# A change to a kernel

A Trainium2 kernel in raw Bass. Each change is traced through the code before it is run; then its result is given, and at the end why.

## The inputs

From the reference program:

~~~python
kernel_name = 'mk_flamingo_gated_d1_seqx_r4_3ad7b4'
~~~

The reference program's inputs, by name, type and shape:

~~~text
x: float32 [32, 100, 256]
ctx_1024: float32 [32, 361, 256]
mask_BxSxS2_bf1: bool [32, 100, 361]
g_xattn: float32 [1]
g_ffn: float32 [1]
L0_xattn_Wq: float32 [256, 256]
L0_xattn_bq: float32 [256]
L0_xattn_Wk: float32 [256, 256]
L0_xattn_bk: float32 [256]
L0_xattn_Wv: float32 [256, 256]
L0_xattn_bv: float32 [256]
L0_xattn_Wo: float32 [256, 256]
L0_xattn_bo: float32 [256]
L0_ffn_q_w: float32 [1024, 256]
L0_ffn_k_w: float32 [1024, 256]
L0_ffn_v_w: float32 [64, 256, 128]
L0_ffn_o_w: float32 [64, 128, 256]
L0_ffn_sel_v_w: float32 [64, 256]
L0_ffn_sel_o_w: float32 [64, 256]
L0_ffn_route_scale: float32 [1]
~~~

## The kernel

This version passes the check below. Parts that the changes do not touch are left out, as marked.

~~~python
from contextlib import ExitStack
import concourse.bass as bass
from concourse import mybir
F32 = mybir.dt.float32
F16 = mybir.dt.float16
U8 = mybir.dt.uint8
I32 = mybir.dt.int32
ALU = mybir.AluOpType
ACT = mybir.ActivationFunctionType
AX = mybir.AxisListType.X
NB, SQ, SK, D = 32, 100, 361, 256
T = NB * SQ
P = 128
NT = T // P
DC = D // P
XH, XD = 16, 16
XG = P // XD
KC = 3
CLOSE = 4
HEAD = (0, 2, 4, 6, 1, 3, 5, 7, 8, 10, 12, 14, 9, 11, 13, 15)
KW = -(-SK // KC)
SKP = KC * KW
KL = SK - (KC - 1) * KW
H, E, PD = 8, 8, 128
# ... lines 25 to 31 left out
def at_least(eng, sem, value):
    if not isinstance(value, int) or value > 0:
        eng.wait_ge(sem, value)
def pass_wait(eng, passed):
    eng.sem_inc(passed, 1)
class Batch:
    def __init__(self, n, par, half):
        self.n, self.par, self.half = n, par, half
    def next(self):
        return Batch(self.n + 1, 1 - self.par, self.half + self.par)
    def before(self):
        return Batch(self.n - 1, 1 - self.par, self.half - (1 - self.par))
def fixed(n):
    return Batch(n, n % 2, n // 2)
def batches(eng, body, tail=4):
    body(fixed(0))
    body(fixed(1))
    with eng.Fori(1, (NB - tail) // 2) as i:
        body(Batch(2 * i, 0, i))
        body(Batch(2 * i + 1, 1, i))
    for n in range(NB - tail, NB):
        body(fixed(n))
def is_first(b):
    return isinstance(b.n, int) and b.n == 0
def is_last(b):
    return isinstance(b.n, int) and b.n == NB - 1
# ... lines 58 to 61 left out
def later(b, n):
    if isinstance(b.n, int) and b.n + n >= NB:
        return None
    for _ in range(n):
        b = b.next()
    return b
class Store:
# ... lines 69 to 72 left out
    def psum(self, name, shape):
        return self.ctx.enter_context(self.nc.psum_tensor(name, shape, F32))
# ... lines 75 to 110 left out
def stage_queries(nc, k, sems, cross, big, x, g_xattn, g_ffn, wq_t, bq, ctx_t, weights, biases, q_parts):
    with ExitStack() as ctx:
        m, held = Store(nc, ctx), Store(nc, sems)
        xt = big[:, 0:NT * D].rearrange("p (t d) -> p t d", d=D)
        xnt = m.sbuf("q_xnt", [P, DC, T])
        wq = m.sbuf("q_wq", [P, DC, D])
# ... lines 117 to 122 left out
        pt = m.psum("q_pt", [P, 2, 512])
        pq = m.psum("q_pq", [P, 4, 512])
# ... lines 125 to 140 left out
        def tiles_beside(n):
            g = next(g for g in range(GROUPS) if n in units(g))
# ... lines 143 to 184 left out
        def gpsimd(pool):
# ... lines 186 to 190 left out
            pool.memset(cross.qst[:, :, :, :], 0.0).then_inc(s_zero, 1)
# ... lines 192 to 241 left out
        def scalar(act, between):
            def root(g):
                cut = slice(TILES * g, TILES * (g + 1))
                act.wait_ge(s_step, 6 * g + 1)
                act.activation(std[:, cut], mv[:, cut, 1], ACT.Sqrt).then_inc(s_std, 1)
            def copy_turned(t):
                act.wait_ge(s_t, t + 1)
                act.activation(xnt[:, :, t * P:(t + 1) * P],
                               pt[:, t % 2, 0:DC * P].rearrange("p (c n) -> p c n", c=DC),
                               ACT.Copy).then_inc(s_xnt, 1)
            root(0)
            for t in tiles(0):
                copy_turned(t)
            root(1)
            act.wait_ge(s_w, 32)
            for g in range(GROUPS):
                for n in units(g):
                    c, w = n % DC, n // DC
                    if n == 5:
                        root(3)
                    act.wait_ge(s_q, n + 1)
                    act.activation(qhi[:, c, w * NW:(w + 1) * NW], pq[:, n % 4, 0:NW],
                                   ACT.Identity, bias=bqc[:, c:c + 1]).then_inc(s_hi, 1)
                    between(CROSS_AT.get(n, -1))
                    for t in tiles_beside(n):
                        if t == 9:
                            root(2)
                        copy_turned(t)
                if g == GROUPS - 3:
                    root(g + 2)
                    act.wait_ge(s_g, 32)
                    act.activation(k.tanh_g[:, :], k.tanh_g[:, :], ACT.Tanh).then_inc(s_tanh, 1)
        def tensor(pe, between):
            def turn(t):
                pe.wait_ge(s_xn, t + 1)
                at_least(pe, s_xnt, t - 1)
                for c in range(DC):
                    last = pe.transpose(pt[:, t % 2, c * P:(c + 1) * P],
                                        xt[:, t, c * P:(c + 1) * P], k.ident[:, :])
                last.then_inc(s_t, 1)
            pe.wait_ge(s_id, 2)
            for t in tiles(0):
                turn(t)
            for g in range(GROUPS):
                if g == 0:
                    pe.wait_ge(s_w, 32)
                pe.wait_ge(s_xnt, TILES * (g + 1))
                for n in units(g):
                    c, w = n % DC, n // DC
                    at_least(pe, s_lo, n - 3)
                    for kc in range(DC):
                        last = pe.matmul(pq[:, n % 4, 0:NW], wq[:, kc, c * P:(c + 1) * P],
                                         xnt[:, kc, w * NW:(w + 1) * NW],
                                         start=kc == 0, stop=kc == DC - 1)
                    last.then_inc(s_q, 1)
                    between(CROSS_AT.get(n, -1))
                    for t in tiles_beside(n):
                        turn(t)
        programs = Programs()
        programs.sync, programs.gpsimd = sync, gpsimd
        programs.vector, programs.scalar, programs.tensor = vector, scalar, tensor
        programs.s_weights, programs.s_split, programs.s_tanh = s_cw, s_clo, s_tanh
        programs.s_zero, programs.s_stored = s_zero, s_out
        return programs
def stage_cross(nc, k, sems, queries, cross, f, x, ctx_t, mask, q_parts, k_parts, big, mv, x1, sel_t, q_t, k_t):
# ... lines 307 to 312 stand in the diff
        if lag <= i < XH + lag:
            work(b, i - lag)
        elif i < lag and not is_first(b):
            work(b.before(), i - lag + XH)
    with ExitStack() as ctx:
        m, held = Store(nc, ctx), Store(nc, sems)
        wo, bkc, bvc, bor = cross.w[:, 2, :, :], cross.bkc, cross.bvc, cross.bor
        whi, wlo, ctxb, ctxh, ctxl = cross.whi, cross.wlo, cross.ctxb, cross.ctxh, cross.ctxl
        qst, vz, ex = cross.qst, cross.vz, cross.ex
        ones, bvb, tgbo, khi, klo = cross.ones, cross.bvb, cross.tgbo, cross.khi, cross.klo
        kst, mraw, mbias, xb, xbias = cross.kst, cross.mraw, cross.mbias, cross.xb, cross.xbias
        x1b = big[0:SQ, :].rearrange("p (b d) -> p b d", d=D)
        st, smv = m.sbuf("c_st", [SQ, 6]), m.sbuf("c_smv", [SQ, 2, 2])
        sm = m.sbuf("c_sm", [SQ, 4, SK])
        nmax = m.sbuf("c_nmax", [SQ, 4])
        ext = m.sbuf("c_ext", [KW, RING, KC * SQ])
        den = m.sbuf("c_den", [SQ, 2, XH])
        rden = m.sbuf("c_rden", [SQ, XH])
        rdx = m.sbuf("c_rdx", [SQ, XH, XD])
        rt = m.sbuf("c_rt", [P, DC * SQ])
# ... lines 333 to 341 stand in the diff
            held.sems(f"c_s_{n}", 2) for n in ("ctx", "kwh", "kwl", "kst", "qst", "mask", "x", "st"))
        s_k, s_khi, s_klo, s_v, s_vz, s_mb, s_xb = (
            held.sem(f"c_s_{n}") for n in ("k", "khi", "klo", "v", "vz", "mb", "xb"))
        s_s, s_sm, s_ex, s_t, s_extd, s_exta, s_pv = (
            held.sem(f"c_s_{n}") for n in ("s", "sm", "ex", "tr", "extd", "exta", "pv"))
        s_pass_dve, s_pass_pool, s_pass_sp = (held.sem(f"c_s_pass_{n}") for n in ("dve", "pool", "sp"))
        s_bn, s_mv, s_kept, s_xr, s_xc = (held.sem(f"c_s_{n}") for n in ("bn", "mv", "kept", "xr", "xc"))
        def leaves(b):
            return isinstance(b.n, int) and b.n >= NB - 2
        def x1_at(b):
            return x1b[:, b.n, :] if leaves(b) else x1s[:, b.par, :]
        def moments_at(b):
            return mv[0:SQ, b.par, :] if leaves(b) else smv[:, b.par, :]
        s_ch, s_cl = held.sem("c_s_ch"), held.sem("c_s_cl")
        s_rd, s_rdx, s_r, s_rt, s_an, s_o, s_x1 = (
            held.sem(f"c_s_{n}") for n in ("rd", "rdx", "r", "rt", "an", "o", "x1"))
        def wait_copy(eng, b, h):
            if h < 0:
                if is_first(b):
                    return
                b, h = b.before(), h + XH
            by_act = sum(j in ACT_COPIES for j in range(h + 1))
            if h in ACT_COPIES:
                eng.wait_ge(s_exta, len(ACT_COPIES) * b.n + by_act)
            else:
                eng.wait_ge(s_extd, (XH - len(ACT_COPIES)) * b.n + h + 1 - by_act)
        def sync_programs(sp):
            def load_ctx(b):
                at_least(sp, s_cl, b.n - 1)
                sp.dma_start(ctxb[:, b.par, :, :],
                             ctx_t[b.n, :, :].rearrange("(c p) s -> p c s", p=P)
                             ).then_inc(s_ctx[b.par], 16)
            def load_queries(b):
                at_least(sp, s_s, XH * (b.n - 1))
                for ab in range(2):
                    for r in range(4):
                        row = 64 * ab + XD * r
                        src = q_parts[r // 2, :, bass.ds(b.n * SQ, SQ)].rearrange(
                            "(j a d) q -> a d j q", a=2, d=XD)
                        sp.dma_start(qst[row:row + XD, b.par, ab::2, :], src[ab]).then_inc(s_qst[b.par], 16)
            def load_rest(b):
                at_least(sp, s_mb, b.n - 1)
                pass_wait(sp, s_pass_sp)
                sp.dma_start(mraw[:, b.par, :], mask[b.n, :, :]).then_inc(s_mask[b.par], 16)
                at_least(sp, s_xb, b.n - 1)
                sp.dma_start(xb[:, b.par, :], x[bass.ds(b.n * SQ, SQ), :]).then_inc(s_x[b.par], 16)
            def stack_keys(b):
                for part, done, src, landed in ((0, s_khi, khi, s_kwh), (1, s_klo, klo, s_kwl)):
                    sp.wait_ge(done, DC * (b.n + 1))
                    sp.dma_start(k_parts[b.par, :, part, :, :].rearrange("a p s -> p a s"),
                                 src[:, b.par, :, :]).then_inc(landed[b.par], 16)
                at_least(sp, s_s, XH * (b.n - 1))
                for landed in (s_kwh, s_kwl):
                    sp.wait_ge(landed[b.par], 16 * (b.half + 1))
                for ab in range(2):
                    src = k_parts[b.par, ab, :, :, :].rearrange("t (d j) s -> (t d) j s", d=XD)
                    for pair in range(2):
                        row = 64 * ab + 2 * XD * pair
                        sp.dma_start(kst[row:row + 2 * XD, b.par, :, :], src).then_inc(s_kst[b.par], 16)
            def store(b):
                sp.wait_ge(s_x1, b.n + 1)
                sp.dma_start(x1[bass.ds(b.n * SQ, SQ), :], x1_at(b)).then_inc(s_st[b.par], 16)
            def load_router(n):
# ... lines 405 to 425 left out
            def body(b):
                if not is_last(b):
                    n = b.next()
# ... lines 429 to 432 left out
                if has_two_before(b):
                    store(b.before().before())
# ... lines 435 to 448 left out
        def gpsimd(pool):
            def split(b):
                pool.wait_ge(s_ctx[b.par], 16 * (b.half + 1))
                at_least(pool, s_v, KC * (b.n - 1))
# ... lines 453 to 460 left out
            def widen_mask(b):
                pool.wait_ge(s_mask[b.par], 16 * (b.half + 1))
                at_least(pool, s_sm, XH * (b.n - 1))
                pass_wait(pool, s_pass_pool)
                pool.tensor_scalar(mbias[:, b.par, :], mraw[:, b.par, :], BIG, -BIG,
                                   ALU.mult, ALU.add).then_inc(s_mb, 1)
            def bias_x(b):
                pool.wait_ge(s_x[b.par], 16 * (b.half + 1))
                at_least(pool, s_x1, b.n - 1)
                pool.tensor_tensor(xbias[:, b.par, :], xb[:, b.par, :], tgbo[0:SQ, :],
                                   ALU.add).then_inc(s_xb, 1)
            def spread(b):
                pool.wait_ge(s_rd, b.n + 1)
                at_least(pool, s_r, b.n)
                pass_wait(pool, s_pass_pool)
                pool.tensor_copy(rdx[:, :, :], rden[:, :].unsqueeze(2).broadcast_to([SQ, XH, XD])
                                 ).then_inc(s_rdx, 1)
            def normalize_pair(b):
# ... lines 479 to 481 left out
                for n in (b, b.next()):
                    pool.tensor_scalar(xt[:, n.par, :], x1s[:, n.par, :], smv[:, n.par, 0:1],
                                       k.roots.root[:, n.par:n.par + 1], ALU.subtract, ALU.mult
                                       ).then_inc(s_kept, 1)
                for n in (b, b.next()):
                    pool.wait_ge(s_kept, n.n + 3)
                    pool.tensor_copy(x1b[:, n.n, :], xt[:, n.par, :]).then_inc(s_xc, 1)
            PARTS = 4
            PART = H * PD // PARTS
            def split_selector():
                pool.wait_ge(f.s_sel, 16)
                pool.tensor_scalar(f.shi[:, :, :], f.sst[:, :, :], WS, None, ALU.mult).then_inc(f.s_high, 1)
                pool.wait_ge(f.s_high, 1)
                pool.tensor_scalar(f.sst[:, :, :], f.sst[:, :, :], WS, None, ALU.mult).then_inc(f.s_scaled, 1)
                pool.wait_ge(f.s_scaled, 1)
                pool.tensor_tensor(f.slo[:, :, :], f.sst[:, :, :], f.shi[:, :, :],
                                   ALU.subtract).then_inc(f.s_low, 1)
            def split_router(n):
                w, part = divmod(n, PARTS)
                src = f.wst[:, w, :, part * PART:(part + 1) * PART]
                cut = slice(w * H * PD + part * PART, w * H * PD + (part + 1) * PART)
                pool.wait_ge(f.s_loaded[n // 2], 16)
                pool.tensor_scalar(f.qkhi[:, :, cut], src, WS, None, ALU.mult).then_inc(f.s_high, 1)
                pool.wait_ge(f.s_high, n + 2)
                pool.tensor_scalar(src, src, WS, None, ALU.mult).then_inc(f.s_scaled, 1)
                pool.wait_ge(f.s_scaled, n + 2)
                pool.tensor_tensor(f.qklo[:, :, cut], src, f.qkhi[:, :, cut],
                                   ALU.subtract).then_inc(f.s_low, 1)
            def body(b):
                if not is_first(b):
                    spread(b.before())
                bias_x(b)
                if has_three_before(b) and b.par:
                    normalize_pair(b.before().before().before())
                if later(b, 1):
                    widen_mask(later(b, 1))
                if later(b, 3):
                    split(later(b, 3))
                if isinstance(b.n, int) and b.n == NB - TAIL + 1:
                    split_selector()
                if isinstance(b.n, int) and 0 <= b.n - NB + TAIL - 2 < 2 * PARTS:
                    split_router(b.n - NB + TAIL - 2)
            pool.sem_inc(s_kept, 2)
            pool.memset(k.roots.one_half[:, :], 1.5).then_inc(s_pass_pool, 1)
            widen_mask(fixed(0))
            split(fixed(2))
            pool.wait_ge(s_tg, 1)
            batches(pool, body, TAIL)
            spread(fixed(NB - 1))
        def vector_programs(dve):
            def bias_values():
                dve.memset(ones[:, :], 1.0).then_inc(s_one, 1)
                dve.wait_ge(s_one, 1)
                dve.wait_ge(queries.s_weights, 48)
                for c in range(DC):
                    dve.tensor_scalar(bvb[:, c, :], ones[:, :], bvc[:, c:c + 1], None,
                                      ALU.mult).then_inc(s_bvb, 1)
            def key_lo(b, c):
                dve.wait_ge(s_khi, DC * b.n + c + 1)
                at_least(dve, s_kwl[b.par], 16 * b.half)
                dve.scalar_tensor_tensor(out=klo[:, b.par, c, :], in0=p_p[:, c, 0:SK],
                                         scalar=bkc[:, c:c + 1], in1=khi[:, b.par, c, :],
                                         op0=ALU.add, op1=ALU.subtract).then_inc(s_klo, 1)
            def masked(b, h):
                if h == 0:
                    dve.wait_ge(s_mb, b.n + 1)
                dve.wait_ge(s_s, XH * b.n + h + 1)
# ... lines 549 to 555 stand in the diff
                if h in ACT_COPIES:
                    return
                dve.wait_ge(s_t, XH * b.n + h + 1)
                at_least(dve, s_pv, XH * b.n + h + 1 - RING)
                dve.tensor_copy(ext[:, h % RING, :], p_t[0:KW, h % 2, 0:KC * SQ]).then_inc(s_extd, 1)
            def invert(b):
                dve.wait_ge(s_ex, XH * (b.n + 1))
                at_least(dve, s_rdx, b.n)
                dve.reciprocal(rden[:, :], den[:, b.par, :]).then_inc(s_rd, 1)
            def normalize(b):
# ... lines 566 to 572 stand in the diff
                if not leaves(b):
# ... lines 574 to 580 stand in the diff
                dve.wait_ge(s_x1, b.n + 1)
                at_least(dve, s_mv, b.n)
                pass_wait(dve, s_pass_dve)
                dve.bn_stats(st[:, :], x1_at(b)).then_inc(s_bn, 1)
            def mean_var(b):
                dve.wait_ge(s_bn, b.n + 1)
                if not leaves(b):
                    dve.wait_ge(s_kept, b.n + 1)
                pass_wait(dve, s_pass_dve)
                dve.bn_aggr(moments_at(b), st[:, :]).then_inc(s_mv, 1)
            def start(n):
                if n in (0, 3):
                    for c in range(DC):
                        key_lo(fixed(n // 3), c)
                elif n == 4:
                    bias_values()
                elif n == 6:
                    dve.wait_ge(s_bo, 1)
                    dve.wait_ge(queries.s_tanh, 1)
                    dve.tensor_scalar(tgbo[:, :], p_p[:, 0, 0:D], k.tanh_g[:, 0:1], None,
                                      ALU.mult).then_inc(s_tg, 1)
            def tail(b, step):
                if step == 0:
                    residual(b)
                if step == 1:
                    moments(b)
                if step == 2:
                    mean_var(b)
            def body(b):
                for i in range(XH):
                    lagging(b, i, LAG_C, copy_ext)
                    masked(b, i)
                    if i in (3, 5) and later(b, 2):
# ... lines 614 to 630 stand in the diff
                moments(last)
                mean_var(last)
            return start, rest
        def scalar_programs(act):
            def key_hi(b, c):
                act.wait_ge(s_k, DC * b.n + c + 1)
                at_least(act, s_kwh[b.par], 16 * b.half)
                act.activation(khi[:, b.par, c, :], p_p[:, c, 0:SK], ACT.Identity,
                               bias=bkc[:, c:c + 1]).then_inc(s_khi, 1)
            def values(b, c):
                if c == 0:
                    at_least(act, s_pv, XH * (b.n - 1))
                act.wait_ge(s_v, KC * b.n + c + 1)
                rows = KW if c < KC - 1 else KL
                act.activation(vz[0:rows, b.par, c, :, 0:3:2, :],
                               p_p[0:rows, c % 2, 0:D].rearrange("p (j a d) -> p j a d", a=2, d=XD),
                               ACT.Copy, scale=1.0 / WS).then_inc(s_vz, 1)
            def exp(b, h):
                if h == 0:
                    at_least(act, s_rd, b.n - 1)
                act.wait_ge(s_sm, XH * b.n + h + 1)
                at_least(act, s_t, XH * b.n + h - 3)
                act.activation(ex[:, h % 4, 0:SK], sm[:, h % 4, :], ACT.Exp, scale=-1.0,
                               bias=nmax[:, h % 4:h % 4 + 1],
                               accum_out=den[:, b.par, HEAD[h]:HEAD[h] + 1]).then_inc(s_ex, 1)
# ... lines 656 to 662 stand in the diff
                        key_hi(fixed(n // 3), c)
                elif n == 1:
                    act.wait_ge(queries.s_zero, 2)
                    values(fixed(0), 0)
                    values(fixed(0), 1)
                elif n == 2:
                    values(fixed(0), 2)
            def copy_ext(b, h):
                if h not in ACT_COPIES:
                    return
                act.wait_ge(s_t, XH * b.n + h + 1)
                at_least(act, s_pv, XH * b.n + h + 1 - RING)
                act.activation(ext[:, h % RING, :], p_t[0:KW, h % 2, 0:KC * SQ], ACT.Copy
                               ).then_inc(s_exta, 1)
            def body(b):
                for i in range(XH):
                    lagging(b, i, LAG_E, copy_ext)
                    if i in (2, 4) and later(b, 2):
                        key_hi(later(b, 2), i // 4)
                    if i == 7 and not is_first(b):
                        copy_rt(b.before())
                    if i in (8, 11, 14) and not is_last(b):
                        values(b.next(), (8, 11, 14).index(i))
                    exp(b, i)
            def rest():
                act.wait_ge(queries.s_zero, 3)
                batches(act, body)
                last = fixed(NB - 1)
                for i in range(XH, XH + LAG_E):
                    lagging(last, i, LAG_E, copy_ext)
                copy_rt(last)
                act.wait_ge(s_rt, NB)
                act.activation(warm[:, :], rt[:, 0:1], ACT.Sigmoid)
            return start, rest
        def tensor_programs(pe):
            def keys(b, c, kc):
                if kc == 0:
                    if c == 0:
                        pe.wait_ge(s_cl, b.n + 1)
                    done = b.n if isinstance(b.n, int) and b.n < 2 else b.n - 1
                    at_least(pe, s_vz, KC * done - c)
                for i, (w, x) in enumerate(((whi, ctxh), (whi, ctxl), (wlo, ctxh))):
                    last = pe.matmul(p_p[:, c, 0:SK], w[:, 0, kc, c * P:(c + 1) * P],
                                     x[:, b.par, kc, :], start=kc == 0 and i == 0,
                                     stop=kc == DC - 1 and i == 2)
                if kc == DC - 1:
                    last.then_inc(s_k, 1)
            def values(b, c, kc):
                if kc == 0:
                    if c == KC - 1:
                        pe.wait_ge(s_vz, KC * b.n + 1)
                    elif is_last(b):
                        pe.wait_ge(s_vz, KC * b.n)
                    else:
                        keyed = b.n if is_first(b) else b.n + 1
                        pe.wait_ge(s_klo, DC * keyed + c + 1)
                rows = KW if c < KC - 1 else KL
                for i, (x, w) in enumerate(((ctxh, whi), (ctxh, wlo), (ctxl, whi))):
                    last = pe.matmul(p_p[0:rows, c % 2, 0:D], x[:, b.par, kc, c * KW:c * KW + rows],
                                     w[:, 1, kc, :], start=kc == 0 and i == 0,
                                     stop=kc == DC - 1 and i == 2)
                if kc == DC - 1:
                    last.then_inc(s_v, 1)
            def scores(b, h):
# ... lines 727 to 734 stand in the diff
                wait_copy(pe, b, h - 2)
                for c in range(KC):
                    last = pe.transpose(p_t[0:KW, h % 2, c * SQ:(c + 1) * SQ],
                                        ex[:, h % 4, c * KW:(c + 1) * KW], k.ident[0:SQ, 0:SQ])
                last.then_inc(s_t, 1)
            def attend(b, h):
                if h % CLOSE != CLOSE - 1:
                    return
# ... lines 743 to 749 stand in the diff
                    if copied:
                        wait_copy(pe, b, copied[-1])
                for c in range(KC):
                    for n in range(first, h + 1):
# ... lines 754 to 760 stand in the diff
                        if c == KC - 1:
# ... lines 762 to 776 stand in the diff
            def start(n):
                if n in (0, 3):
                    for m in range(DC * DC):
                        keys(fixed(n // 3), m // DC, m % DC)
                elif n == 1:
                    for m in range(2 * DC):
                        values(fixed(0), m // DC, m % DC)
                elif n == 2:
                    for m in range(DC):
                        values(fixed(0), 2, m)
                elif n == 5:
                    pe.wait_ge(s_bvb, DC)
                    pe.wait_ge(s_klo, 2 * DC)
                    pe.wait_ge(queries.s_weights, 48)
                    for c in range(DC):
                        pe.matmul(p_p[:, 0, 0:D], bvb[:, c, :], wo[:, c, :], start=c == 0, stop=False)
                    pe.matmul(p_p[:, 0, 0:D], ones[0:1, :], bor[:, :], start=False,
                              stop=True).then_inc(s_bo, 1)
# ... lines 795 to 810 stand in the diff
            def rest():
                pe.wait_ge(s_tg, 1)
                batches(pe, body)
                last = fixed(NB - 1)
                for i in range(XH, XH + LAG_A):
                    lagging(last, i, LAG_T, turn)
                    lagging(last, i, LAG_A, attend)
                turn_rden(last)
                for c in range(DC):
                    project(last, c)
            return start, rest
        programs = Programs()
        programs.sync, programs.gpsimd = sync_programs, gpsimd
        programs.vector, programs.scalar, programs.tensor = vector_programs, scalar_programs, tensor_programs
        return programs
class Programs:
    pass
def stage_attention_in(nc, queries, cross):
    with nc.Block() as block:
        @block.sync
        def _(sp):
            start, rest = cross.sync(sp)
            queries.sync(sp, start)
            rest()
        @block.gpsimd
        def _(pool):
            queries.gpsimd(pool)
            cross.gpsimd(pool)
        @block.vector
        def _(dve):
            start, rest = cross.vector(dve)
            queries.vector(dve, start)
            rest()
        @block.scalar
        def _(act):
            start, rest = cross.scalar(act)
            queries.scalar(act, start)
            rest()
        @block.tensor
        def _(pe):
            start, rest = cross.tensor(pe)
            queries.tensor(pe, start)
            rest()
def stage_experts_in(nc, k, sems, f, big, mv, v_t, rs, qk_out, v_out):
    with ExitStack() as ctx:
        m, held = Store(nc, ctx), Store(nc, sems)
        x1t = big[0:SQ, :].rearrange("p (b d) -> p b d", d=D)
        prob = big[:, 0:T].rearrange("p (g e) -> p g e", e=E)
        pick2 = big[:, T:2 * T].rearrange("p (g e) -> p g e", e=E)
        pick1 = k.gates[:, :].rearrange("p (g e) -> p g e", e=E)
        wst, qkhi, qklo, shi, slo = f.wst, f.qkhi, f.qklo, f.shi, f.slo
        m1, m2, top, tot = (m.sbuf(f"e_{n}", [P, NT * 2 * H]) for n in ("m1", "m2", "top", "tot"))
        order = m.sbuf("e_order", [P, E])
        rsb = m.sbuf("e_rs", [P, 1])
        VW = 2 * E * PD
        vw = m.sbuf("e_vw", [P, H // 2 * 2 * DC * VW], F16)
        vhalf = vw[:, :].rearrange("p (i w c n) -> p i w c n", i=H // 2, w=2, n=VW)
        xhi, xlo = (m.sbuf(f"e_x{n}", [P, DC, T], F16) for n in ("hi", "lo"))
        out = m.sbuf("e_out", [P, 2 * T])
        qko = out[:, :].rearrange("p (u t) -> p u t", u=2)
        vout = out[:, :].rearrange("p (t a d) -> p t a d", a=2, d=PD)
        acc = m.sbuf("e_acc", [P, 2, 2, PD])
        dsum = m.sbuf("e_dsum", [P, 2, PD])
        rest = big[:, 2 * T:2 * T + 12 * PD].rearrange("p (a e d) -> p a e d", a=2, d=PD)
        tmp, tsum = rest[:, :, 0:4, :], rest[:, :, 4:6, :]
        tsum1 = m.sbuf("e_tsum1", [P, 2, PD])
        p_t = m.psum("e_pt", [P, 4, 512])
        p_v = m.psum("e_pv", [P, 2, 2, 512])
# ... lines 879 to 1052 left out
        def scalar(act):
# ... lines 1054 to 1057 left out
            for t in range(NB):
                bank, tok = turned(t)
                act.wait_ge(s_t, t + 1)
                act.activation(xhi[:, :, tok], bank, ACT.Copy).then_inc(s_xhi, 1)
# ... lines 1062 to 1066 left out
            with act.Fori(0, H) as i:
                for u in range(2):
                    act.wait_ge(s_qo[u], 16 * i + 16)
                    for c in range(NC):
                        act.wait_ge(s_qk, NC * (2 * i + u) + c + 1)
                        act.activation(qko[:, u, c * NW:(c + 1) * NW], p_q[:, c % QF, 0:NW],
                                       ACT.Copy).then_inc(s_qe, 1)
            act.sem_inc(s_av, 8)
            def unit(i, t, hh):
# ... lines 1076 to 1078 left out
                for e in range(4):
                    gate = k.gates[:, bass.ds(t * P + 2 * E * i + E * hh + 4 + e, 1)]
                    act.activation(tmp[:, hh, e, :], p_v[:, hh, 1, e * PD:(e + 1) * PD], ACT.Copy,
# ... lines 1082 to 1090 left out
        def tensor(pe):
            def logits(t):
# ... lines 1093 to 1095 left out
                at_least(pe, s_p, t - QF + 1)
# ... lines 1097 to 1102 left out
            for t in range(NB):
                if t >= NB - 2:
                    pe.wait_ge(s_xn, t - NB + 3)
                at_least(pe, s_xlo, t - 3)
# ... lines 1107 to 1114 left out
            def project(u):
                for w in range(NC):
                    if isinstance(u, int) and u == 0 and w < QF:
                        pe.wait_ge(s_p, NT - QF + w + 1)
                    else:
                        pe.wait_ge(s_qe, NC * u + w + 1)
                    tok = slice(w * NW, (w + 1) * NW)
                    for n, (c, a, b) in enumerate((c, a, b) for c in range(DC)
                                                  for a, b in ((qkhi, xhi), (qkhi, xlo), (qklo, xhi))):
                        last = pe.matmul(p_q[:, w % QF, 0:NW], a[:, c, bass.ds(u * PD, PD)],
                                         b[:, c, tok], start=n == 0, stop=n == 3 * DC - 1)
                    last.then_inc(s_qk, 1)
            project(0)
            with pe.Fori(1, 2 * H) as u:
                project(u)
            pe.wait_ge(s_qe, QF + 2 * H * NC - 2)
            pe.wait_ge(s_vlo, H)
            def unit(i, t, hh):
# ... lines 1133 to 1135 left out
                for half in range(2):
# ... lines 1137 to 1140 left out
                    col = 2 * DC * VW * i + E * PD * hh + half * 512
                    for j, (c, a, w) in enumerate((c, a, w) for c in range(DC)
                                                  for a, w in ((xhi, 0), (xhi, 1), (xlo, 0))):
                        last = pe.matmul(p_v[:, hh, half, :], a[:, c, bass.ds(t * P, P)],
                                         vw[:, bass.ds(col + (w * DC + c) * VW, 512)],
# ... lines 1146 to 1161 left out
def stage_attention_out(nc, k, sems, experts, x1, qk, v, o_w, y):
# ... lines 1163 to 1166 left out
    TT = 3
    ACT_PAIRS = ((2,), (0, 3), (2,))
    DVE_PAIRS = tuple(tuple(q for q in range(4) if q not in a) for a in ACT_PAIRS)
# ... lines 1170 to 1173 left out
    PIECE = E * D // PIECES
    class Tile:
        def __init__(self, h, j, place, last=False):
# ... lines 1177 to 1221 left out
    with ExitStack() as ctx:
# ... lines 1223 to 1227 left out
        wst = m.sbuf("o_wst", [P, E * D])
        tmp = m.sbuf("o_tmp", [P, ACT_TURN, 2, D])
        chi, clo = (m.sbuf(f"a_c{n}", [P, 2 * T], F16) for n in ("hi", "lo"))
        whi, wlo = (m.sbuf(f"o_w{n}", [P, 2, E * D], F16) for n in ("hi", "lo"))
        main = m.sbuf("o_main", [P, NT, D])
        side = m.sbuf("o_side", [P, NT, D])
        p_s = m.psum("a_ps", [P, 2, 512])
        p_t, p_c = (m.psum(f"a_p{n}", [P, 512]) for n in "tc")
        p_y = m.psum("o_py", [P, 4, 2, D])
# ... lines 1237 to 1247 left out
        def load_qk(sp, b):
            h, tok = b.n // NGR, bass.ds(b.n % NGR * GC, GC)
            at_least(sp, s_s, b.n - 1)
# ... lines 1251 to 1253 left out
        def load_piece(sp, h, jj):
            sp.dma_start(wst[:, bass.ds(jj * PIECE, PIECE)],
                         o_w[:, bass.ds(h * E * D + jj * PIECE, PIECE)]).then_inc(s_w, 16)
# ... lines 1257 to 1261 left out
        def load_v(sp, b):
            h, tok = b.n // NGR, bass.ds(b.n % NGR * GC, GC)
            at_least(sp, s_c, b.n - 1)
# ... lines 1265 to 1267 left out
        def sync(sp, store_values):
# ... lines 1269 to 1272 left out
            def groups(h, jj, last=False):
                for u in range(2):
                    b = Batch(NGR * h + 2 * jj + u, u, NGR // 2 * h + jj)
                    if not (last and u == 1):
                        load_qk(sp, b.next())
# ... lines 1278 to 1353 left out
        def vector(dve, last_pair):
            dve.sem_inc(s_side, DVE_AHEAD)
            def maxima(b):
                dve.wait_ge(s_s, b.n + 1)
                dve.tensor_reduce(out=mx[:, b.par, :], in_=p_s[0:SQ, b.par, 0:GC].rearrange(
                    "p (i s) -> p i s", i=GB), axis=AX, op=ALU.max).then_inc(s_mx, 1)
                dve.wait_ge(s_mx, b.n + 1)
                at_least(dve, s_ex, b.n - 1)
                dve.tensor_scalar(mxs[:, b.par, :], mx[:, b.par, :], -SCALE, None,
                                  ALU.mult).then_inc(s_mxs, 1)
            def invert(b):
                dve.wait_ge(s_ex, b.n + 1)
                at_least(dve, s_n, b.n - 1)
                dve.reciprocal(rsum[:, b.par, :], sums[:, b.par, :]).then_inc(s_rs, 1)
            def copy_ext(b):
                dve.wait_ge(s_t, b.n + 1)
                at_least(dve, s_c, b.n)
                dve.tensor_copy(ext[:, :], p_t[0:SQ, 0:GC]).then_inc(s_ext, 1)
            def low(b, col):
                dve.wait_ge(s_hi, b.n + 1)
                dve.tensor_tensor(clo[:, col], p_c[:, 0:GC], chi[:, col],
# ... lines 1375 to 1388 left out
            def group(b, tiles):
                maxima(b)
                if not is_first(b):
                    copy_ext(b.before())
# ... lines 1393 to 1395 left out
                if not is_first(b):
                    low(b.before(), place(b.before()))
# ... lines 1398 to 1419 left out
        def scalar(act, last_pair):
            act.sem_inc(s_av, 2 * ACT_AHEAD)
            def exps(b):
                at_least(act, s_rs, b.n - 1)
                act.wait_ge(s_mxs, b.n + 1)
                at_least(act, s_t, b.n - 1)
                for i in range(GB):
                    cut = slice(i * SQ, (i + 1) * SQ)
                    last = act.activation(ex[:, b.par, cut], p_s[0:SQ, b.par, cut], ACT.Exp,
# ... lines 1429 to 1431 left out
            def high(b, col):
                act.wait_ge(s_c, b.n + 1)
                act.activation(chi[:, col], p_c[:, 0:GC], ACT.Copy).then_inc(s_hi, 1)
            def tile(h, buf, x):
                for r, q in enumerate(ACT_PAIRS[x.place]):
                    act.wait_ge(s_p, 4 * NT * h + 4 * x.t + q + 1)
                    if r == 0:
                        before = len(ACT_PAIRS[-1 if x.last else (x.place - 1) % TT])
                        act.wait_ge(s_pool, POOL_AHEAD + 2 * (x.act - before))
                    for j in range(2):
                        gate = k.gates[:, bass.ds(x.t * P + HE + h * E + 2 * q + j, 1)]
                        act.activation(tmp[:, slot(x, r), j, :], p_y[:, q, j, :], ACT.Copy,
                                       scale=gate).then_inc(s_av, 1)
            def group(b, tiles):
# ... lines 1446 to 1448 left out
                if not is_first(b):
                    high(b.before(), place(b.before()))
                for one in tiles[1:]:
                    one()
            def piece(h, buf, jj):
                act.wait_ge(s_w, 16 * (PIECES if isinstance(h, int) and h == 0 else PIECES * h + jj + 1))
                cut = bass.ds(jj * PIECE, PIECE)
                act.activation(whi[:, buf, cut], wst[:, cut], ACT.Copy, scale=WS).then_inc(s_whi, 1)
# ... lines 1457 to 1462 left out
        def tensor(pe, last_pair):
            def scores(b):
                pe.wait_ge(s_q[b.par], 16 * (b.half + 1))
                pe.wait_ge(s_k[b.par], 16 * (b.half + 1))
                at_least(pe, s_ex, b.n - 1)
                for i in range(GB):
                    cut = slice(i * SQ, (i + 1) * SQ)
                    last = pe.matmul(p_s[0:SQ, b.par, cut], qb[:, b.par, cut], kb[:, b.par, cut],
                                     start=True, stop=True)
                last.then_inc(s_s, 1)
            def turn(b):
                pe.wait_ge(s_n, b.n + 1)
                at_least(pe, s_ext, b.n)
# ... lines 1476 to 1479 left out
            def attend(b):
                pe.wait_ge(s_v[b.par], 16 * (b.half + 1))
                pe.wait_ge(s_ext, b.n + 1)
                at_least(pe, s_lo, b.n)
# ... lines 1484 to 1487 left out
            def tile(h, buf, x):
# ... lines 1489 to 1493 left out
                before = TT - 1 if x.place == 0 or x.last else x.place - 1
                for q in range(4):
                    if q in ACT_PAIRS[before]:
                        left = len(ACT_PAIRS[before]) - 1 - ACT_PAIRS[before].index(q)
                        pe.wait_ge(s_av, 2 * (ACT_AHEAD + x.act - left))
                    else:
                        left = len(DVE_PAIRS[before]) - 1 - DVE_PAIRS[before].index(q)
                        pe.wait_ge(s_side, DVE_AHEAD + x.dve - left)
                    cut = slice(2 * D * q, 2 * D * (q + 1))
# ... lines 1503 to 1507 left out
            def group(b, tiles, after_values=False):
                scores(b)
                if not is_first(b):
                    turn(b.before())
# ... lines 1512 to 1516 left out
                if not is_first(b):
                    attend(b.before())
# ... lines 1519 to 1561 left out
def cross_inputs(nc, ctx):
    c = Constants()
    m = Store(nc, ctx)
    c.w = m.sbuf("c_w", [P, 3, DC, D])
    c.bkc, c.bvc = m.sbuf("c_bk", [P, DC]), m.sbuf("c_bv", [P, DC])
    c.bor = m.sbuf("c_bo", [1, D])
    c.whi, c.wlo = (m.sbuf(f"c_w{n}", [P, 2, DC, D], F16) for n in ("hi", "lo"))
    c.ctxb = m.sbuf("c_ctx", [P, 2, DC, SK])
    c.ctxh, c.ctxl = (m.sbuf(f"c_ctx{n}", [P, 2, DC, SK], F16) for n in ("hi", "lo"))
    c.qst = m.sbuf("c_qst", [P, 2, XH, SQ], F16)
    c.vz = m.sbuf("c_v", [KW, 2, KC, XH // 2, 3, XD])
    c.ex = m.sbuf("c_ex", [SQ, 4, SKP])
    c.ones, c.bvb, c.tgbo = m.sbuf("c_ones", [P, P]), m.sbuf("c_bvb", [P, DC, P]), m.sbuf("c_tgbo", [P, D])
    c.khi, c.klo = (m.sbuf(f"c_k{n}", [P, 2, DC, SK], F16) for n in ("hi", "lo"))
    c.kst = m.sbuf("c_kst", [P, 2, XH // 2, SK], F16)
    c.mraw, c.mbias = m.sbuf("c_mraw", [SQ, 2, SK], U8), m.sbuf("c_mbias", [SQ, 2, SK])
    c.xb, c.xbias = m.sbuf("c_xb", [SQ, 2, D]), m.sbuf("c_xbias", [SQ, 2, D])
# ... lines 1579 to 1589 left out
def flamingo(nc, x, ctx_t, mask, g_xattn, g_ffn, wq, bq, wk, bk, wv, bv, wo, bo, sel, qw, kw, vw, ow, rs, y):
    def scratch(name, shape, dt=F32):
        return nc.dram_tensor(name, shape, dt, kind="Internal").ap()
    q_parts = scratch("q_parts", [2, D, T], F16)
    k_parts = scratch("k_parts", [2, DC, 2, P, SK], F16)
    x1 = scratch("x1", [T, D])
    qk = scratch("qk", [2 * H, PD, T])
    v = scratch("v", [T, H * PD])
    with ExitStack() as ctx, ExitStack() as sems:
        k = constants(nc, ctx)
        with ExitStack() as inner:
            m = Store(nc, inner)
            big = m.sbuf("big", [P, NB * D])
            mv = m.sbuf("x1_mv", [P, 2, 2])
            f = router_weights(nc, inner, sems)
            with ExitStack() as innermost, ExitStack() as own:
                c = cross_inputs(nc, innermost)
                queries = stage_queries(nc, k, own, c, big, x, g_xattn, g_ffn, wq, bq, ctx_t, (wk, wv, wo), (bk, bv, bo), q_parts)
# ... lines 1608 to 1612 left out
def kernel(**inputs):
# ... lines 1614 to 1622 left out
    def keys_first_by_parity(a):
        return a.reshape(XH // 2, 2, XD, -1).transpose(1, 2, 0, 3).reshape(D, -1)
    sel = np.concatenate([arr("L0_ffn_sel_v_w"), arr("L0_ffn_sel_o_w")], axis=0)
    arrays = {
        "x": np.ascontiguousarray(arr("x").reshape(T, D)),
# ... lines 1628 to 1635 left out
        "wo": turned("L0_xattn_Wo"), "bo": arr("L0_xattn_bo"),
# ... lines 1637 to 1639 left out
        "v_w": np.ascontiguousarray(arr("L0_ffn_v_w").transpose(1, 0, 2).reshape(D, HE * PD)),
        "o_w": np.ascontiguousarray(arr("L0_ffn_o_w").transpose(1, 0, 2).reshape(PD, HE * D)),
# ... lines 1642 to 1645 left out
    args = [nc.dram_tensor(n, a.shape, mybir.dt.from_np(a.dtype), kind="ExternalInput").ap()
            for n, a in ins.items()]
    y = nc.dram_tensor("y", (T, D), F32, kind="ExternalOutput").ap()
    flamingo(nc, *args, y)
    r = run_bass_kernel_spmd(nc, [ins], core_ids=[0])
    return r.results[0]["y"].reshape(NB, SQ, D)
~~~

## The check

Each version is built for the chip and then run in the instruction-level simulator with its race detector on. The run must end, and the outputs must be finite and agree with the reference within bounds. A version can fail by a data race, a semaphore race, a deadlock, NaN or inf, wrong values, a read of memory that it has not written, or a refusal by the build. The simulator fills memory that was never written with NaN and refuses most reads of bytes that still belong to an earlier tile.

## Change 1, to the kernel above

~~~diff
--- before.py
+++ after.py
@@ -307,6 +307,8 @@
     LAG_T, LAG_C, LAG_E, LAG_A = 4, 5, 4, 6
     RING = 2 * CLOSE
     RT = 256
+    BANK = (0, 1, 2) * 4 + (0, 1, 2, 1)
+    BACK = tuple(next(d for d in range(1, XH) if BANK[h - d] == BANK[h]) for h in range(XH))
     ACT_COPIES = (1, 4, 7, 10, 13, 15)
     TAIL = 12
     def lagging(b, i, lag, work):
@@ -333,9 +335,9 @@
         an = m.sbuf("c_an", [P, DC * SQ])
         x1s, xt = (m.sbuf(f"c_x1{n}", [SQ, 2, D]) for n in "st")
         warm = m.sbuf("c_warm", [P, 1])
-        p_s = m.psum("c_ps", [P, 2, 512])
+        p_s = m.psum("c_ps", [P, 3, 512])
         p_t = m.psum("c_pt", [P, 2, 512])
-        p_a = m.psum("c_pa", [P, 2, 512])
+        p_a = m.psum("c_pa", [P, 512])
         p_p = m.psum("c_pp", [P, 2, 512])
         s_one, s_bvb, s_bo, s_tg = (held.sem(f"c_s_{n}") for n in ("one", "bvb", "bo", "tg"))
         s_ctx, s_kwh, s_kwl, s_kst, s_qst, s_mask, s_x, s_st = (
@@ -549,7 +551,7 @@
                 at_least(dve, s_ex, XH * b.n + h - 3)
                 pass_wait(dve, s_pass_dve)
                 dve.tensor_tensor_reduce(
-                    out=sm[:, h % 4, :], in0=p_s[0:SQ, h % 2, 0:SK], in1=mbias[:, b.par, :],
+                    out=sm[:, h % 4, :], in0=p_s[0:SQ, BANK[h], 0:SK], in1=mbias[:, b.par, :],
                     scale=-0.25 / WS, scalar=BIG, op0=ALU.add, op1=ALU.min,
                     accum_out=nmax[:, h % 4:h % 4 + 1]).then_inc(s_sm, 1)
             def copy_ext(b, h):
@@ -566,7 +568,7 @@
                 dve.wait_ge(s_pv, XH * (b.n + 1))
                 dve.wait_ge(s_rt, b.n + 1)
                 at_least(dve, s_o, b.n)
-                dve.tensor_tensor(an[:, :], p_a[:, b.par, 0:DC * SQ], rt[:, :], ALU.mult).then_inc(s_an, 1)
+                dve.tensor_tensor(an[:, :], p_a[:, 0:DC * SQ], rt[:, :], ALU.mult).then_inc(s_an, 1)
             def residual(b):
                 dve.wait_ge(s_o, b.n + 1)
                 dve.wait_ge(s_xb, b.n + 1)
@@ -574,7 +576,7 @@
                     dve.wait_ge(s_kept, b.n + 1)
                     dve.wait_ge(s_st[b.par], 16 * (b.half + 1))
                     pass_wait(dve, s_pass_dve)
-                dve.scalar_tensor_tensor(out=x1_at(b), in0=p_a[0:SQ, b.par, 0:D],
+                dve.scalar_tensor_tensor(out=x1_at(b), in0=p_a[0:SQ, RT:RT + D],
                                          scalar=k.tanh_g[0:SQ, 0:1], in1=xbias[:, b.par, :],
                                          op0=ALU.mult, op1=ALU.add).then_inc(s_x1, 1)
             def moments(b):
@@ -614,17 +616,16 @@
                         key_lo(later(b, 2), i // 5)
                     if i == 2 and not is_first(b):
                         invert(b.before())
-                    if i == 9 and not is_first(b):
+                    if i == 8 and not is_first(b):
                         normalize(b.before())
                     if has_two_before(b):
                         tail(b.before().before(), i)
-                    if is_last(b):
-                        tail(b.before(), i - 12)
             def rest():
                 batches(dve, body)
                 last = fixed(NB - 1)
                 for i in range(XH, XH + LAG_C):
                     lagging(last, i, LAG_C, copy_ext)
+                    tail(last.before(), i - XH)
                 invert(last)
                 normalize(last)
                 residual(last)
@@ -656,7 +657,7 @@
             def copy_rt(b):
                 act.wait_ge(s_r, b.n + 1)
                 at_least(act, s_an, b.n)
-                act.activation(rt[:, :], p_a[:, b.par, RT:RT + DC * SQ], ACT.Copy).then_inc(s_rt, 1)
+                act.activation(rt[:, :], p_a[:, RT:RT + DC * SQ], ACT.Copy).then_inc(s_rt, 1)
             def start(n):
                 if n in (0, 3):
                     for c in range(DC):
@@ -727,8 +728,8 @@
                 if h == 0:
                     pe.wait_ge(s_kst[b.par], 64 * (b.half + 1))
                     pe.wait_ge(s_qst[b.par], 128 * (b.half + 1))
-                at_least(pe, s_sm, XH * b.n + h - 1)
-                pe.matmul(p_s[0:SQ, h % 2, 0:SK], qst[:, b.par, HEAD[h], :], kst[:, b.par, HEAD[h] // 2, :],
+                at_least(pe, s_sm, XH * b.n + h + 1 - BACK[h])
+                pe.matmul(p_s[0:SQ, BANK[h], 0:SK], qst[:, b.par, HEAD[h], :], kst[:, b.par, HEAD[h] // 2, :],
                           start=True, stop=True).then_inc(s_s, 1)
             def turn(b, h):
                 pe.wait_ge(s_ex, XH * b.n + h + 1)
@@ -743,7 +744,9 @@
                 first = h - CLOSE + 1
                 if first == 0:
                     pe.wait_ge(s_vz, KC * (b.n + 1))
-                    at_least(pe, s_x1, b.n - 1)
+                    at_least(pe, s_an, b.n)
+                if first == 2 * CLOSE:
+                    at_least(pe, s_x1, b.n)
                 mine = range(first, h + 1)
                 for by_act in (False, True):
                     copied = [n for n in mine if (n in ACT_COPIES) == by_act]
@@ -754,7 +757,7 @@
                         head = HEAD[n]
                         row, col, odd = 32 * (head % XG // 2), SQ * (head // XG), head % 2
                         v = vz[:, b.par, c, head // 2, :, :].rearrange("p a d -> p (a d)")
-                        last = pe.matmul(p_a[row:row + 32, b.par, col:col + SQ],
+                        last = pe.matmul(p_a[row:row + 32, col:col + SQ],
                                          v[:, XD * odd:XD * odd + 32],
                                          ext[:, n % RING, c * SQ:(c + 1) * SQ],
                                          start=odd == 0 and c == 0, stop=odd == 1 and c == KC - 1)
@@ -762,15 +765,16 @@
                             last.then_inc(s_pv, 1)
             def turn_rden(b):
                 pe.wait_ge(s_rdx, b.n + 1)
+                at_least(pe, s_x1, b.n)
                 for c in range(DC):
                     src = rdx[:, c * XG:(c + 1) * XG, :].rearrange("p h d -> p (h d)")
-                    last = pe.transpose(p_a[:, b.par, RT + c * SQ:RT + (c + 1) * SQ], src,
+                    last = pe.transpose(p_a[:, RT + c * SQ:RT + (c + 1) * SQ], src,
                                         k.ident[0:SQ, 0:SQ])
                 last.then_inc(s_r, 1)
             def project(b, c):
                 if c == 0:
                     pe.wait_ge(s_an, b.n + 1)
-                last = pe.matmul(p_a[0:SQ, b.par, 0:D], an[:, c * SQ:(c + 1) * SQ], wo[:, c, :],
+                last = pe.matmul(p_a[0:SQ, RT:RT + D], an[:, c * SQ:(c + 1) * SQ], wo[:, c, :],
                                  start=c == 0, stop=c == DC - 1)
                 if c == DC - 1:
                     last.then_inc(s_o, 1)
@@ -795,16 +799,14 @@
             ahead = {0: (2, keys, 0, 0), 2: (2, keys, 0, 1), 3: (2, keys, 1, 0), 4: (2, keys, 1, 1),
                      6: (1, values, 0, 0), 7: (1, values, 0, 1), 8: (1, values, 1, 0), 10: (1, values, 1, 1), 11: (1, values, 2, 0), 12: (1, values, 2, 1)}
             behind = {6: (turn_rden,), 14: (project, 0), 15: (project, 1)}
-            behind_last = {6: (turn_rden,), 11: (project, 0), 12: (project, 1)}
             def body(b):
                 for i in range(XH):
                     scores(b, i)
                     if i in ahead and later(b, ahead[i][0]):
                         n, work, *args = ahead[i]
                         work(later(b, n), *args)
-                    owed = behind_last if is_last(b) else behind
-                    if i in owed and not is_first(b):
-                        work, *args = owed[i]
+                    if i in behind and not is_first(b):
+                        work, *args = behind[i]
                         work(b.before(), *args)
                     lagging(b, i, LAG_T, turn)
                     lagging(b, i, LAG_A, attend)
~~~

### Trace

1. The hunks, in order.
 - `BANK` and `BACK` are new index tables.
 - `p_s` goes from 2 banks to 3 and `p_a` from 2 to 1.
 - `masked` reads `p_s[..., BANK[h], ...]`.
 - `normalize` reads `p_a` columns 0:200.
 - `residual` reads `p_a` columns 256:512.
 - DVE `normalize` moves from i=9 to i=8. The last batch's `tail` moves from i=12..14 into `rest`.
 - `copy_rt` reads columns 256:456.
 - `scores` writes `BANK[h]` and waits `s_sm` at `h + 1 - BACK[h]`.
 - `attend` waits `s_an` at first==0 and `s_x1` at first==8, and writes columns 0:200.
 - `turn_rden` also waits `s_x1`. `project` writes 256:512.
 - `behind_last` is removed.

2. Tables. `BANK` is 0,1,2 four times, then 0,1,2,1. Negative indices wrap to the previous batch, as intended.
 - BACK[0]: indices 15,14,13,12 hold 1,2,1,0, giving 4. BACK[1]: 0, then index 15 holds 1, giving 2. BACK[2]: h=1, h=0, index 15, index 14, giving 4.
 - BACK[3..14] are 3. BACK[15] is 2 (h=13).
 - The wait counts: the earlier user of the bank is score g-BACK, whose `masked` brings `s_sm` to g-BACK+1, which is `XH*b.n + h + 1 - BACK[h]`. Batch 1, h=0: 16+1-4=13, the count after (0,12). Batch 0, h=1: 0, so no wait. Batch 31, h=15: 496+14=510, after (31,13).
 Each bank is reused only after its DVE read.

3. Space. 3+2+1+2 is 8 banks, as 2+2+2+2 was. `p_p` still follows six banks, so the interleaved `start` steps still keep clear of the query stage's six (`q_pt` 2, `q_pq` 4). The first two `p_s` banks still lie over `q_pt`.

4. If allocation is sequential, the new third `p_s` bank lies over `pq` bank 0. Can `scores(0,2)`, with no `s_sm` wait, overtake the last read of that bank? PE reaches it after `scores(0,0)`, which waits `s_qst[0]` ≥ 128. Those loads are issued by SP and read `q_parts`, which is made from `qhi` and the low part. In `stage_attention_in`, `queries.sync(sp, start)` precedes `rest()` on SP. If the loads are in `rest` and the stores on SP, every low part was awaited first. The lines that place the first `load_queries` and the stores are left out, so this stays a small residual risk.

5. PE order on the one `p_a` bank, within body b: i=1 `attend(b-1,11)`; i=5 `attend(b-1,15)`; i=6 `turn_rden(b-1)`; i=9 `attend(b,3)`; i=13 `attend(b,7)`; i=14, 15 `project(b-1)`.
 Does a start clear an open group? The Trainium skill's PSUM page says a `first_mm` clears the bits, not data, of the whole bank in the quadrants written.
 - Heads 0,2,4,6 open at i=9 in four quadrants, and their odd partners close at i=13; nothing touches the bank between.
 - `project` opens at 14 and closes at 15, and `attend` returns early for h=8 and h=9.
 - Heads 8.. open at i=1 of the next body and close at i=5; `turn_rden` comes only at i=6.
 Closed groups keep their data. Columns 0:200 and 256:512 are disjoint, and 256+256=512 ends exactly at the bank. No partial sum is lost.

6. Bank conflicts of PE against readers. The skill's rule is by bank and quadrant, so disjoint columns do not help.
 - `copy_rt(b)` follows `s_r`. The next PE write is `attend(b+1,3)`, with `at_least(pe, s_an, b.n)` demanding b+1, so `normalize(b)` is done; that one waited `s_rt` ≥ b+1, so the ACT read is done too.
 - `normalize(b)` itself lies between `turn_rden(b)` and that attend.
 - `residual(b)` follows `project(b,1)` at i=15 of body b+1. The next PE write is `attend(b+1,11)`, first==8, waiting `s_x1` ≥ b+1, which `residual(b)` supplies.
 - ACT against DVE: `copy_rt(b)` follows `turn_rden(b)`, which waits `s_x1` ≥ b, so `residual(b-1)` is over; `normalize(b)` follows `s_rt`.
 All three readers are ordered through completion semaphores.

7. Deadlock at i=9: `attend(b+1,3)` needs `normalize(b)`, now at DVE i=8. Ahead of it on DVE are `copy_ext(b+1,3)`, needing `turn(b+1,3)` (PE i=7), and `masked(b+1,8)`, needing `scores(8)`; both precede i=9 on PE. `normalize` needs `s_pv` 16(b+1) (i=5) and `s_rt`. ACT does `copy_rt` at i=7 after `turn_rden` at PE i=6, which needs `s_rdx` from `spread`, after DVE `invert` at i=2. The `s_an` term in `copy_rt` is an earlier batch's. No cycle.

8. Deadlock at i=1: `attend(b+1,11)` needs `residual(b)`, at DVE i=0 of body b+2. Before it stand `copy_ext(b+1,11)`, needing `turn(b+1,11)` (PE i=15, done) and `s_pv` 16(b+1)+4 (done at i=9), and `masked(b+2,0)`, needing `scores(b+2,0)` and `exp(b+1,12)`. `residual` also needs `s_o` (done), `s_xb`, `s_kept`, `s_st`. `s_kept` ≥ b+1, with the two initial counts, needs moments no later than b-1, finished at DVE body b+1, i=2. The pool's `spread(b)` ahead of that pair needs only `invert(b)`, also i=2. The credit for `s_st` is unprinted and unchanged; its stores concern earlier batches. It closes.

9. Last batch. `project(30)` now runs at i=14, 15 of body 31. DVE `rest` i=16 does `copy_ext(31,11)`, then `residual(30)`; i=17 and 18 do moments and mean_var. Steps 3 and 4 do nothing. PE `rest` i=17 does `turn(31,13)`, then `attend(31,11)`, waiting `s_x1` ≥ 31, which `residual(30)` supplies without needing that attend. DVE `copy_ext(31,12)` wants `s_pv` ≥ 501, and after `attend(31,7)` it is 504. For h=14 it is 503, for ACT's h=15 it is 504. Then `turn_rden(31)` has `s_x1` ≥ 31, followed by `copy_rt`, `normalize`, `project`, `residual(31)`. The `st` buffer is protected: `moments(31)` waits `s_mv` ≥ 31. Counts of `s_x1`, `s_bn`, `s_mv` still end at 32.

10. First batch: `at_least` drops the zero waits on `s_an` and `s_x1` at b=0. `attend(0,3)` reaches `p_a` only after `s_ex` and the copies, hence after DVE and ACT have left the query stage.

11. Semaphore sources: `s_sm`, `s_an` and `s_x1` are each incremented by DVE alone. New operands: DVE `residual` and `normalize` have one PSUM input each, the other in SBUF; row starts 0/32/64/96 are unchanged.

12. Weighing: no fault follows from the printed lines. The riskiest new access is PE reusing the single `p_a` bank against `residual`, closed by `if first == 2 * CLOSE: at_least(pe, s_x1, b.n)`. The hand-over of `pq` bank 0 to `scores(0,2)` keeps a little doubt. The forecast is a pass.

Verdict before the run: it passes the check (chance of passing: 85 in 100).

### Result

The version passed the check. It also gave the right result on a Trainium2 chip.

## Why change 1 passed

A near version failed with a data race:

~~~text
PsumBankConflict: PSUM bank conflict (core 0): DVE READ(c_pa) and the earlier PE WRITE(c_pa) both use PSUM bank 5, partitions 0-31, and nothing orders them: the earlier instruction is PE instruction #395 and engine DVE is only synchronized with PE instructions through #380.
Prior Instruction I-4179 :  PE Matmult out=[dt.float32@c_pa_set+100:[[512, 32], [1, 100]]] in=[dt.float32@c_ext_set+100:[[2400, 121], [1, 100]], dt.float32@c_v_set+1728:[[2304, 121], [1, 32]]] start_tensor_calc=False stop_tensor_calc=False tile_size=(128, 32) tile_position=(0, 0) 
[cut]
~~~

From that version to this one:

~~~diff
--- before.py
+++ after.py
@@ -621,6 +621,4 @@
                     if has_two_before(b):
                         tail(b.before().before(), i)
-                    if is_last(b):
-                        tail(b.before(), i - 12)
             def rest():
                 batches(dve, body)
@@ -628,4 +626,5 @@
                 for i in range(XH, XH + LAG_C):
                     lagging(last, i, LAG_C, copy_ext)
+                    tail(last.before(), i - XH)
                 invert(last)
                 normalize(last)
@@ -747,4 +746,6 @@
                     pe.wait_ge(s_vz, KC * (b.n + 1))
                     at_least(pe, s_an, b.n)
+                if first == 2 * CLOSE:
+                    at_least(pe, s_x1, b.n)
                 mine = range(first, h + 1)
                 for by_act in (False, True):
@@ -778,7 +779,4 @@
                 if c == DC - 1:
                     last.then_inc(s_o, 1)
-            def project_whole(b):
-                for c in range(DC):
-                    project(b, c)
             def start(n):
                 if n in (0, 3):
@@ -802,5 +800,4 @@
                      6: (1, values, 0, 0), 7: (1, values, 0, 1), 8: (1, values, 1, 0), 10: (1, values, 1, 1), 11: (1, values, 2, 0), 12: (1, values, 2, 1)}
             behind = {6: (turn_rden,), 14: (project, 0), 15: (project, 1)}
-            behind_last = {6: (turn_rden,), 9: (project_whole,)}
             def body(b):
                 for i in range(XH):
@@ -809,7 +806,6 @@
                         n, work, *args = ahead[i]
                         work(later(b, n), *args)
-                    owed = behind_last if is_last(b) else behind
-                    if i in owed and not is_first(b):
-                        work, *args = owed[i]
+                    if i in behind and not is_first(b):
+                        work, *args = behind[i]
                         work(b.before(), *args)
                     lagging(b, i, LAG_T, turn)
~~~

The weakest place is the single `p_a` bank. `residual` reads columns 256:512 while `attend` writes columns 0:200 of that same bank. The PSUM skill page gives the rule: engines are kept apart by bank and quadrant, so disjoint columns do not help.

PE writes `project(b,1)` at i=15 of body b+1. DVE does `residual(b)` at i=0 of body b+2, and PE reaches `attend(b+1,11)` at i=1 of that body. Only `if first == 2 * CLOSE: at_least(pe, s_x1, b.n)` makes that attend wait for `residual(b)`.

The near version lacked the line. Its message names a DVE read of `c_pa` against a PE write in bank 5, partitions 0-31. The write's operands decode to this attend: output column 100, `ext` slot 0 with c=1, and `vz` offset 1728 = 1152 + 384 + 192, which is parity 1, c=1, head 8. That is n=8, the first head of `attend(b,11)` with b odd. The DVE reader is not named; it is likely `residual` of the batch before.

The other reuses are ordered. `attend(b+1,3)` waits on `s_an`, `turn_rden` waits on `s_x1`, and `normalize` waits on `s_rt`. Delaying the last `tail` to `rest` is safe because DVE reaches `residual(30)` there without needing `attend(31,11)`.

The trace in hindsight. The forecast was right. Step 6 decided it, and step 12 named the very line that the near version lacked.

Step 8 is false in "needs only `invert(b)`": `spread(b)` also waits `at_least(pool, s_r, b.n)`, met by `turn_rden(b-1)` at i=6 of body b. Before `normalize_pair`, `bias_x(b+1)` also waits for `s_x1` at b, supplied by `residual(b-1)` at DVE i=0 of body b+1. Both come earlier, so the conclusion stands.

Step 4 rested on left-out lines; the clean run found no race in that hand-over. Bank 5 in the message fits the sequential layout that steps 3 and 4 assumed. The `s_st` credit in step 8 also stood on unprinted lines; no hang occurred.

To carry over. When a double-buffered PSUM accumulator is folded into one bank, check for every reader that the next PE write to any columns of that bank in the same quadrants is ordered after that reader's completion, directly or through another engine, as `s_an` covers `copy_rt` here because `normalize` waited for `s_rt`.
